# A change to a kernel

A Trainium2 kernel in raw Bass. Each change is traced through the code before it is run; then its result is given, and at the end why.

## The inputs

From the reference program:

~~~python
kernel_name = 'mk_xattn_seq_d1_seqx_r2_80a393'
~~~

The reference program's inputs, by name, type and shape:

~~~text
x: float32 [16, 512, 512]
ctx_1024: float32 [16, 512, 512]
L0_xattn_Wq: float32 [512, 512]
L0_xattn_bq: float32 [512]
L0_xattn_Wk: float32 [512, 512]
L0_xattn_bk: float32 [512]
L0_xattn_Wv: float32 [512, 512]
L0_xattn_bv: float32 [512]
L0_xattn_Wo: float32 [512, 512]
L0_xattn_bo: float32 [512]
L0_xattn_ln1_g: float32 [512]
L0_xattn_ln1_b: float32 [512]
L0_xattn_W1: float32 [512, 2048]
L0_xattn_b1: float32 [2048]
L0_xattn_W2: float32 [2048, 512]
L0_xattn_b2: float32 [512]
L0_xattn_ln2_g: float32 [512]
L0_xattn_ln2_b: float32 [512]
~~~

## The kernel

This version passes the check below. Parts that the changes do not touch are left out, as marked.

~~~python
import numpy as np
import concourse.bass as bass
from concourse import mybir
from contextlib import ExitStack
F32 = mybir.dt.float32
F32R = mybir.dt.float32r
BF16 = mybir.dt.bfloat16
U32 = mybir.dt.uint32
F16 = mybir.dt.float16
ALU = mybir.AluOpType
ACT = mybir.ActivationFunctionType
AX_X = mybir.AxisListType.X
P = 128
HEADS = 16
MASKED = -1e30
LN_EPS = 1e-5
# ... lines 17 to 22 stand in the diff
        self.n, self.parity = n, n % 2
def due(window, slot, slots, items, first, span=1):
    for back in range(BACK + 1):
        k = slot + slots * back - first
        if 0 <= k < span and 0 <= window - back < items:
            yield Item(window - back), k
def after_first(steps):
    return [(item, k) for item, k in steps if item.n]
def wait_for(eng, sem, per, item, c):
    if per * item.n + c > 0:
        eng.wait_ge(sem, per * item.n + c)
def side_by_side(first, second, start, pace):
    at = 0
    for _ in first:
        at += 1
        if at > start and (at - start) % pace == 0:
            next(second)
    for _ in second:
        pass
class Bounds:
    def __init__(self, nc, stack, w1, w2, b1, g1, be1):
        def sb(name, shape, dt=F32):
# ... lines 45 to 51 stand in the diff
            at = b1_cols + n * norm_cols
# ... lines 53 to 73 stand in the diff
    GROUPS = HEADS // 4
    HD = D // HEADS
    QT = S // P
    VW = 3 * HD + 2
    SLOTS = 12 * GROUPS
    SCALE = float(HD) ** -0.5
    PROB_BIAS = PROB_BITS * float(np.log(2.0))
    assert D == S == 512 and HD == 32 and B % 2 == 0 and B > BACK
# ... lines 82 to 92 left out
             ("k", 2), ("q", 2), ("k", 3), ("q", 3)]
    KQ_INDEX = {u: n for n, u in enumerate(u for u in UNITS if u[0] != "v")}
    GROUP_READY = {t: OUT + 4 * UNITS.index(("q", t)) + 1 for t in range(GROUPS)}
# ... lines 96 to 103 stand in the diff
    ST_UNITS = [((0, 0),), ((1, 0), (3, 3 * P)), ((2, 0),)]
    ST_WIDTH = [4 * P, 4 * P, 2 * P]
    FIRST = ("v", "c", "k", "q")
    FIRST_SPLITS = {at: [(w, j) for j in range(KT)] for w, at in (("k", LIN + 1), ("q", LIN + 5))}
    FIRST_TURN = [("v", j // 2) if j % 2 == 0 else ("c", j // 2) for j in range(2 * KT)]
    SHARED_MOVES = 2
    NCHUNK = 2 * KT
    CONSTS = 5 + 6 + 3 + 2
    RAW = KT
    PROBS = 4
    def sem(name):
        return stack.enter_context(nc.semaphore(name))
    with ExitStack() as held:
        def sb(name, shape, dt):
            return held.enter_context(nc.sbuf_tensor(name, shape, dt))
        with ExitStack() as place:
            place.enter_context(nc.sbuf_tensor("first_at", [P, 4, KT, S], F32))
# ... lines 121 to 126 left out
        W = {w: sb(f"w{w}", [P, 2, KT, D], F32R) for w in "vkq"}
        raw = sb("raw", [P, RAW, D], F32)
# ... lines 129 to 136 left out
        bias = {"k": sb("bk", [P, GROUPS], F32), "q": sb("bq", [P, GROUPS], F32)}
# ... lines 138 to 142 left out
        lin_ps = held.enter_context(nc.psum_tensor("lin_ps", [P, 2, 512], F32))
        max_ps = held.enter_context(nc.psum_tensor("max_ps", [P, 2, 512], F32))
        st_ps = held.enter_context(nc.psum_tensor("st_ps", [P, 2, 512], F32))
# ... lines 146 to 150 left out
    raw_loaded = [sem(f"raw_loaded{i}") for i in range(RAW)]
    hi_done = sem("hi_done")
    lo_done = sem("lo_done")
# ... lines 154 to 166 left out
    st_done = sem("st_done")
    exp_done = sem("exp_done")
    pl_done = sem("pl_done")
    pv_done = sem("pv_done")
    o_step = sem("o_step")
    o_out = sem("o_out")
    def chunk_of(kind, j):
        return {"c": 3 * KT, "x": 4 * KT}[kind] + j
# ... lines 175 to 178 left out
        for kind, j in chunks:
# ... lines 180 to 183 left out
        for part in range(3):
# ... lines 185 to 188 left out
    def sync(sp):
        sources = {"v": weights["v"], "c": cT[0], "k": weights["k"], "q": weights["q"]}
        for kind, j in FIRST_TURN + [(k, j) for k in "kq" for j in range(KT)]:
# ... lines 192 to 194 left out
            if (kind, j) == ("k", KT - 1):
                for w in "kq":
                    sp.dma_start(bias[w][:, :], biases[w]).then_inc(const_loaded, 16)
        for j in range(KT):
            sp.dma_start(raw[:, j, :], xT[0, j * P:(j + 1) * P, :]).then_inc(raw_loaded[j], 16)
# ... lines 200 to 202 left out
        for src, at in bounds.small_at:
            sp.dma_start(bounds.small[:, at], src).then_inc(bounds.small_loaded, 16)
        def source(a, item, j):
            return a[item.n, j * P:(j + 1) * P, :]
# ... lines 207 to 216 stand in the diff
                    sp.wait_ge(bounds.spread, 16)
                    sp.dma_start(raw[:, 0, :], bounds.rows.rearrange("p c -> (p c)").rearrange("(a n) -> a n", a=1)
                                 .to_broadcast([P, 4 * P])).then_inc(bounds.gathered, 16)
                for t in range(GROUPS):
                    for item, _ in due(window, s, SLOTS, B, GROUP_READY[t]):
                        wait_for(sp, lin_out, len(UNITS), item, UNITS.index(("q", t)) + 1)
                        wait_for(sp, st_done, SLOTS, item, 12 * t + 12 - SLOTS)
                        for n, (dst, src) in enumerate(heads_moves(t)):
                            if item.n == 0 and t < SHARED_MOVES and n % 2:
                                continue
                            sp.dma_start(dst, src).then_inc(heads_loaded[t], 16)
                if (window, s) == (B, FIRST_LOADS):
                    sp.wait_ge(lin_step, SLOTS * (B - 1) + 4 * UNITS.index(("v", QT - 1)) + 4)
                    for i in range(2):
                        sp.wait_ge(stored[i], 32 * GROUPS // 2)
# ... lines 232 to 235 left out
                for j in range(KT):
                    for item, _ in after_first(due(window, s, SLOTS, B, CTX_LOAD + j)):
                        src = source(cT, item, j)
# ... lines 239 to 244 stand in the diff
                        wait_for(sp, lo_done, NCHUNK, item, chunk_of("c", j) + 1)
                        sp.dma_start(raw[:, j, :], src).then_inc(raw_loaded[j], 16)
                for t in range(GROUPS):
                    for item, _ in due(window, s, SLOTS, B, PV_AT + 12 * t + 14):
                        f = t * P
                        dst = ctx_rows[item.n * S:(item.n + 1) * S, f:f + P]
                        dst = dst.rearrange("(q p) n -> p q n", p=P)
                        src = onorm[:, t % 2, :, :, :].rearrange("p q h d -> p q (h d)")
                        wait_for(sp, o_out, HEADS, item, 4 * t + 4)
                        sp.dma_start(dst[1:P, 0, :], src[1:P, 0, :]).then_inc(stored[t % 2], 16)
                        sp.dma_start(dst[:, 1:QT, :], src[:, 1:QT, :]).then_inc(stored[t % 2], 16)
# ... lines 256 to 264 left out
    def gpsimd(pool):
# ... lines 266 to 288 left out
        for window in range(B + BACK):
            for s in range(SLOTS):
                for item, k in due(window, s, SLOTS, B, ST_AT, SLOTS):
                    w = ST_WIDTH[k % 3]
                    wait_for(pool, exp_done, SLOTS, item, k + 1)
# ... lines 294 to 299 stand in the diff
            wait_for(act, raw_loaded[j], 48 if j < SCANS else 32, item, 16 if kind == "x" else 0)
            act.activation(acts[kind][:, 0, j, :], raw[:, j, :], ACT.Copy).then_inc(hi_done, 1)
        def split_first(n, loaded, src, parts):
            act.wait_ge(loaded, 16)
            act.activation(parts[:, 0, :], src, ACT.Copy).then_inc(hi_done, 1)
        first_split(FIRST_TURN, split_first)
        for window in range(B + BACK):
            for s in range(SLOTS):
# ... lines 308 to 343 left out
                for item, k in due(window, s, SLOTS, B, ST_AT, SLOTS):
# ... lines 345 to 348 left out
                    act.activation(probs[:, k % PROBS, 0:w], st_ps[:, k % 2, 0:w], ACT.Exp, bias=PROB_BIAS,
                                   scale=SCALE)
                    act.activation(prob_hi[:, k % 4, 0:w], st_ps[:, k % 2, 0:w], ACT.Exp, bias=PROB_BIAS,
                                   scale=SCALE
                                   ).then_inc(exp_done, 1)
                yield
    def vector(dve):
# ... lines 356 to 364 left out
        def scales(dve):
            w1, w2, b1, norm = (bounds.top[:, n:n + 1] for n in range(4))
            value, power, scale, evac = bounds.value, bounds.power, bounds.scale, bounds.evac
            dve.wait_ge(bounds.kept, B + 1)
            dve.tensor_scalar(value[:, 0:2], bounds.top[:, 0:2], 1e-12, None, ALU.max).then_inc(bounds.step, 1)
            dve.tensor_scalar(value[:, 2:3], norm, NORM_BOUND, 1e-12, ALU.mult, ALU.max).then_inc(bounds.step, 1)
            dve.tensor_scalar(evac[:, 0:1], norm, 2.0 * D, None, ALU.mult).then_inc(bounds.step, 1)
            dve.wait_ge(bounds.step, 3)
            dve.scalar_tensor_tensor(out=value[:, 3:4], in0=w1, scalar=evac[:, 0:1], in1=b1,
                                     op0=ALU.mult, op1=ALU.add).then_inc(bounds.step, 1)
            dve.wait_ge(bounds.step, 4)
            dve.tensor_scalar(value[:, 3:4], value[:, 3:4], 1e-12, None, ALU.max).then_inc(bounds.step, 1)
            dve.wait_ge(bounds.step, 5)
            dve.tensor_scalar(power[:, :].bitcast(U32), value[:, :].bitcast(U32), 0x7F800000, None, ALU.bitwise_and
                              ).then_inc(bounds.step, 1)
# ... lines 380 to 393 stand in the diff
                    first_split(FIRST_SPLITS.get(s, []), split_first)
                if (window, s) == (0, SLOTS - 1):
                    dve.wait_ge(bounds.small_loaded, 16 * len(bounds.small_at))
                    for column, at in ((2, bounds.b1_part), (3, bounds.norm_part)):
                        dve.tensor_reduce(bounds.top[:, column:column + 1], bounds.small[:, at], AX_X, ALU.max,
                                          apply_absolute_value=True).then_inc(bounds.seen, 1)
                for item, _ in due(window, s, SLOTS, B, SCAN_LOOK):
# ... lines 401 to 412 stand in the diff
                    dve.tensor_reduce(bounds.top[:, :], raw[:, 0, :].rearrange("p (r c) -> p c r", c=4), AX_X, ALU.max
                                      ).then_inc(bounds.kept, 1)
                    scales(dve)
                for h in range(HEADS):
                    t, i = h // 4, h % 4
                    o = o_ps[:, h % 2, 0:QT * VW].rearrange("p (q w) -> p q w", w=VW)
                    for item, _ in due(window, s, SLOTS, B, PV_AT + 3 * h + 3):
                        wait_for(dve, pv_done, SLOTS, item, 3 * h + 3)
# ... lines 421 to 499 left out
    def tensor(pe):
# ... lines 501 to 560 left out
        def values(window, s):
            for item, k in due(window, s, SLOTS, B, PV_AT, SLOTS):
# ... lines 563 to 568 left out
                for m, (kt, at) in enumerate(ST_UNITS[c]):
                    for q in range(kt, QT):
# ... lines 571 to 575 left out
                        last = pe.matmul(o[:, HD:3 * HD + 1], prob_lo[:, k % 4, col:col + P],
                                         v[:, HD:3 * HD + 1], start=False, stop=(c == 2),
                                         skip_group_check=True)
                last.then_inc(pv_done, 1)
        def masks(window, s, opens):
            for item, k in due(window, s, SLOTS, B, ST_AT, SLOTS):
                unit = ST_UNITS[k % 3]
                tiles = st_ps[:, k % 2, :].rearrange("p (c n) -> p c n", n=P)[:, 0:KT:unit[-1][1] // P or KT, :]
                if opens:
                    wait_for(pe, exp_done, SLOTS, item, k + 1 - 2)
                last = pe.matmul(tiles, identb[:, :], mask_k[:, 0:len(unit), :] if k % 3 else mask_k0[:, :, :],
# ... lines 587 to 589 left out
        for window in range(B + BACK):
# ... lines 591 to 604 left out
    programs = Programs(sync, gpsimd, scalar, vector, tensor)
    programs.full_slots = SLOTS * B
    programs.row_stores = 32 * GROUPS // 2
# ... lines 608 to 615 stand in the diff
    programs.o_read = (o_out, HEADS * B)
    return programs
class Programs:
# ... lines 619 to 622 left out
class Early:
    def __init__(self, nc, stack, d):
        self.RAW, self.U = 4, 2
        with ExitStack() as place:
            def sb(name, shape, dt=F32):
                return place.enter_context(nc.sbuf_tensor(name, shape, dt))
# ... lines 629 to 635 left out
        self.raw_loaded = [stack.enter_context(nc.semaphore(f"w_loaded{i}")) for i in range(self.RAW)]
        self.o_loaded = [stack.enter_context(nc.semaphore(f"o_loaded{u}")) for u in range(self.U)]
        self.x_loaded = stack.enter_context(nc.semaphore("x_loaded"))
# ... lines 639 to 641 left out
    def load_blocks(self, sp, u, rows, loaded):
        for b in range(P // 32):
            src = rows.rearrange("(a t) (j b f) -> b t j a f", t=32, f=32, b=P // 32)[b]
            dst = self.o_in[32 * b:32 * b + 32, u, :].rearrange("t (j a f) -> t j a f", f=32, a=P // 32)
# ... lines 646 to 650 left out
    def load_first(self, sp, ctx_rows, x, wo, columns):
        T = self.U * P
# ... lines 653 to 655 left out
        for tile, src in columns:
            sp.dma_start(tile[:, :], src).then_inc(self.columns_loaded, 16)
    def load_vectors(self, sp, vectors):
        for names, loaded in ((FRONT_VECTORS, self.front_loaded), (BACK_VECTORS, self.back_loaded)):
            for v in names:
                src = vectors[v].rearrange("(a n) -> a n", a=1)
                sp.dma_start(self.vec[v][:, :], src.to_broadcast([P, src.shape[1]])).then_inc(loaded, 16)
def feed(nc, stack, ctx_rows, x, wo, w1, w2, b1c, bvc, early, out, bounds, before):
    N, D = x.shape
    FF = w1.shape[1]
    KT, FT = D // P, FF // P
    U = early.U
    T = U * P
    CHUNKS = N // T
    SLOTS = FT
    assert early.RAW == KT
    assert D == 512 and FT == 16 and N % T == 0 and CHUNKS % 2 == 0 and CHUNKS > BACK
    LOAD = 0
    ADD_BO = 2
    OTR = 2
    PROJ = 5
    RES = 7
# ... lines 678 to 690 stand in the diff
    raw_loaded, o_loaded, x_loaded = early.raw_loaded, early.o_loaded, early.x_loaded
    front_loaded, back_loaded = early.front_loaded, early.back_loaded
    x1_rows = nc.dram_tensor("x1_rows", [T, D], F32, kind="Internal").ap()
    with ExitStack() as held:
        def sb(name, shape, dt=F32):
            return held.enter_context(nc.sbuf_tensor(name, shape, dt))
# ... lines 697 to 703 stand in the diff
        W1 = sb("W1", [P, 2, KT, FF], F16)
        x1_halves = sb("x1_halves", [P, 2, 2, KT, T], F16)
# ... lines 706 to 717 stand in the diff
        gate = sb("gate", [P, 2, 1])
        sd = sb("sd", [P, 2, U])
        ve = sb("ve", [P, 2, U])
# ... lines 721 to 727 stand in the diff
    bv_hi = sem("bv_hi")
    bv_lo = sem("bv_lo")
    bv_done = sem("bv_done")
# ... lines 731 to 743 left out
    ln_sd = [sem("ln1_sd"), sem("ln2_sd")]
    ln_scaled = [sem("ln1_scaled"), sem("ln2_scaled")]
    ln_out = [sem("ln1_out"), sem("ln2_out")]
# ... lines 747 to 777 stand in the diff
        def token_rows(a, item):
            return a[item.n * T:(item.n + 1) * T, :]
        for window in range(CHUNKS + BACK):
            for s in range(SLOTS):
                for item, _ in after_first(due(window, s, SLOTS, CHUNKS, LOAD)):
# ... lines 783 to 785 left out
                    for i in range(2):
                        sp.wait_ge(early.stored[i], before.row_stores * (item.n // 2 + 1))
# ... lines 788 to 801 left out
                for item, _ in due(window, s, SLOTS, CHUNKS, STORE):
                    dst = token_rows(out, item).rearrange("(u p) n -> p u n", p=P)
# ... lines 804 to 807 left out
    def gpsimd(pool):
        for window in range(CHUNKS + BACK):
            for s in range(SLOTS):
                for u in range(U):
                    if (window, s) == (0, BV_AT + 2 + u):
                        pool.wait_ge(x_loaded, 16)
                        pool.wait_ge(bo_step, 3)
                        pool.tensor_tensor(x_in[:, u, :], x_in[:, u, :], (vec["bo"] if u else bo_row0)[:, :], ALU.add
                                           ).then_inc(bo_added, 1)
                    for item, _ in after_first(due(window, s, SLOTS, CHUNKS, ADD_BO + u)):
                        wait_for(pool, x_loaded, 16, item, 16)
                        added = vec["bo"] if u or item.parity else bo_row0
                        pool.tensor_tensor(x_in[:, u, :], x_in[:, u, :], added[:, :], ALU.add
                                           ).then_inc(bo_added, 1)
                    for item, _ in due(window, s, SLOTS, CHUNKS, X1_TURN + u):
                        wait_for(pool, x1_stored[u], 16, item, 16)
                        if item.n == 0:
# ... lines 825 to 830 stand in the diff
            wait_for(act, ln_var[norm], 1, item, 1)
            act.activation(sd[:, norm, :], ve[:, norm, :], ACT.Sqrt).then_inc(ln_sd[norm], 1)
        for window in range(CHUNKS + BACK):
            for s in range(SLOTS):
                for kind, at in ((0, OTR), (1, X1_TURN)):
                    for u in range(U):
                        for item, _ in due(window, s, SLOTS, CHUNKS, at + (1 + 2 * u, u)[kind]):
                            n = U * kind + u
                            both = turned[:, item.parity, :, :, u * P:(u + 1) * P]
# ... lines 840 to 846 left out
                            else:
                                wait_for(act, ctx_turned, U, item, u + 1)
                                if item.n == 0 and u == 0:
                                    act.wait_ge(*before.outputs_staged)
# ... lines 851 to 853 left out
                            act.activation(both[:, 0, :, :], block_turned[:, :, :], ACT.Copy).then_inc(turned_hi, 1)
                if (window, s) == (0, OTR + 1):
                    act.wait_ge(early.columns_loaded, 32)
                    act.activation(bv_parts[:, 0, :, :], bvc[:, :].unsqueeze(2).to_broadcast([P, KT, P]), ACT.Copy
                                   ).then_inc(bv_hi, 1)
                for n in weights_due(window, s):
                    act.wait_ge(raw_loaded[n % RAW], 16 * (n // RAW + 1))
# ... lines 861 to 873 stand in the diff
                for item, _ in due(window, s, SLOTS, CHUNKS, RES2 + 1):
                    root(1, item)
# ... lines 876 to 889 stand in the diff
            dve.bn_stats(stats[:, norm, u, :], tile).then_inc(ln_step[norm], 1)
        def variance(norm, item, tiles):
            wait_for(dve, ln_step[norm], LNS, item, U)
# ... lines 893 to 896 left out
            dve.tensor_scalar(ve[:, norm, :], mv[:, norm, :, 1], LN_EPS, None, ALU.add).then_inc(ln_var[norm], 1)
            for u, tile in enumerate(tiles):
# ... lines 899 to 901 left out
        def normalise(norm, item, tiles):
# ... lines 903 to 914 left out
            for u, tile in enumerate(tiles):
                wait_for(dve, ln_scaled[norm], U, item, u + 1)
                dve.scalar_tensor_tensor(out=tile, in0=tile, scalar=z[:, u:u + 1],
                                         in1=vec[f"be{norm + 1}"][:, :], op0=ALU.mult, op1=ALU.add
                                         ).then_inc(ln_out[norm], 1)
        for window in range(CHUNKS + BACK):
            for s in range(SLOTS):
                if (window, s) == (0, OTR):
                    dve.wait_ge(*before.v_read)
# ... lines 924 to 930 stand in the diff
                    dve.wait_ge(bo_step, 1)
                    dve.tensor_copy(bo_row0[0:1, :], vec["bo"][0:1, :]).then_inc(bo_step, 1)
                    dve.wait_ge(bo_step, 2)
                    dve.tensor_tensor(vec["bo"][:, :], front[:, 1, :], vec["bo"][:, :], ALU.add
                                      ).then_inc(bo_step, 1)
                for kind, at in ((0, OTR), (1, X1_TURN)):
                    for u in range(U):
                        for item, _ in due(window, s, SLOTS, CHUNKS, at + (2 * u, u)[kind]):
# ... lines 939 to 943 left out
                for kind, at in ((0, OTR), (1, X1_TURN)):
                    for u in range(U):
                        for item, _ in due(window, s, SLOTS, CHUNKS, at + (1 + 2 * u, u)[kind]):
                            n = U * kind + u
                            wait_for(dve, turned_hi, 2 * U, item, n + 1)
                            if kind:
                                both = x1_halves[:, item.parity, :, :, u * P:(u + 1) * P]
                                dve.scalar_tensor_tensor(out=both[:, 1, :, :], in0=block_turned[:, :, :],
                                                         scalar=scale_x1, in1=both[:, 0, :, :], op0=ALU.mult,
                                                         op1=ALU.subtract).then_inc(turned_lo, 1)
                                continue
                            both = turned[:, item.parity, :, :, u * P:(u + 1) * P]
                            dve.tensor_tensor(both[:, 1, :, :], block_turned[:, :, :], both[:, 0, :, :], ALU.subtract
                                              ).then_inc(turned_lo, 1)
                if (window, s) == (0, OTR + 1):
                    dve.wait_ge(bv_hi, 1)
                    dve.tensor_tensor(bv_parts[:, 1, :, :], bvc[:, :].unsqueeze(2).to_broadcast([P, KT, P]),
# ... lines 961 to 979 stand in the diff
                        statistics(0, item, u, tile)
                        if u == U - 1:
# ... lines 982 to 1006 stand in the diff
            for s in range(SLOTS):
                if (window, s) == (0, BV_AT):
                    pe.wait_ge(bv_lo, 1)
                    pe.wait_ge(*before.lin_read)
                    pe.wait_ge(w_lo, KT)
                    for j in range(KT):
                        for m, (aa, aw) in enumerate(((0, 0), (0, 1), (1, 0))):
                            last = pe.matmul(front[:, 1, :], bv_parts[:, aa, j, :], Wo[:, aw, j, :],
                                             start=(j == 0 and m == 0), stop=(j == KT - 1 and m == 2))
                    last.then_inc(bv_done, 1)
                for u in range(U):
                    for item, half in due(window, s, SLOTS, CHUNKS, PROJ + 2 * u, 2):
# ... lines 1019 to 1025 left out
                        for j in range(half * KT // 2, (half + 1) * KT // 2):
                            for m, (aa, aw) in enumerate(((0, 0), (0, 1), (1, 0))):
                                last = pe.matmul(front[:, u, :], turned[:, item.parity, aa, j, u * P:(u + 1) * P],
# ... lines 1029 to 1032 left out
                for item, f in due(window, s, SLOTS, CHUNKS, FFN1, FT):
                    if f == 0:
                        wait_for(pe, turned_lo, 2 * U, item, 2 * U)
                    if item.n == 0:
                        pe.wait_ge(w_lo, w1_chunks(f))
                        if f == 0:
                            pe.wait_ge(*before.max_read)
                    wait_for(pe, h_out, FT, item, f + 1 - 2)
                    for j in range(KT):
                        for m, (aw, aa) in enumerate(((0, 0), (0, 1), (1, 0))):
                            last = pe.matmul(h_ps[:, f % 2, 0:T], W1[:, aw, j, f * P:(f + 1) * P],
# ... lines 1044 to 1062 stand in the diff
INPUTS = ["xT", "cT", "x", "Wq", "Wk", "Wv", "Wo", "W1", "W2", "bq", "bk", "bv", "b1",
          "bo", "g1", "be1", "b2", "g2", "be2"]
FEED_AFTER = 38
FEED_PACE = 2
def build(nc, a, out):
    tokens, d = a["x"].shape
    ctx_rows = nc.dram_tensor("ctx_rows", [tokens, d], F32, kind="Internal").ap()
    vectors = {v: a[v] for v in FRONT_VECTORS + BACK_VECTORS}
    with ExitStack() as stack:
        bounds = Bounds(nc, stack, a["W1"], a["W2"], a["b1"], a["g1"], a["be1"])
# ... lines 1073 to 1120 left out
~~~

## The check

Each version is built for the chip and then run in the instruction-level simulator with its race detector on. The run must end, and the outputs must be finite and agree with the reference within bounds. A version can fail by a data race, a semaphore race, a deadlock, NaN or inf, wrong values, a read of memory that it has not written, or a refusal by the build. The simulator fills memory that was never written with NaN and refuses most reads of bytes that still belong to an earlier tile.

## Change 1, to the kernel above

~~~diff
--- before.py
+++ after.py
@@ -17,6 +17,7 @@
 PROB_BITS = 10
 NORM_BOUND = 24.0
 HALF_TOP = 16384.0
+SUM_TOP = 8192.0
 BACK = 2
 class Item:
     def __init__(self, n):
@@ -45,7 +46,9 @@
             return stack.enter_context(nc.sbuf_tensor(name, shape, dt))
         def sem(name):
             return stack.enter_context(nc.semaphore(name))
-        self.large = [w1.rearrange("r (c n) -> (r c) n", n=512), w2.rearrange("r (c n) -> (r c) n", n=512)]
+        self.w1, self.w2 = (w.rearrange("r (c n) -> (r c) n", n=512) for w in (w1, w2))
+        self.pairs = w2.shape[0] // (2 * P)
+        self.mixed_w2 = nc.dram_tensor("mixed_w2", [P, self.pairs, 7, 256], F32, kind="Internal").ap()
         b1_cols, norm_cols = b1.shape[1], g1.shape[0] // P
         self.small_at = [(b1, slice(0, b1_cols))]
         for n, v in enumerate((g1, be1)):
@@ -53,21 +56,29 @@
             self.small_at.append((v.rearrange("(p n) -> p n", p=P), slice(at, at + norm_cols)))
         self.b1_part, self.norm_part = slice(0, b1_cols), slice(b1_cols, b1_cols + 2 * norm_cols)
         self.small = sb("scan_small", [P, b1_cols + 2 * norm_cols])
-        self.part = sb("scan_part", [P, 2])
+        self.part = sb("scan_part", [P, 1])
         self.top = sb("scan_top", [P, 4])
         self.value = sb("scale_value", [P, 4])
         self.power = sb("scale_power", [P, 4])
         self.scale = sb("scale", [P, 4])
         self.evac = sb("scale_evac", [P, 4])
+        self.less = sb("scale_less", [P, 1])
         self.rows = nc.dram_tensor("scan_rows", [P, 4], F32, kind="Internal").ap()
         self.cleared = sem("scan_cleared")
         self.small_loaded = sem("scan_small_loaded")
         self.seen = sem("scan_seen")
+        self.mixed = sem("w2_mixed")
+        self.mix_stored = sem("w2_mix_stored")
         self.kept = sem("scan_kept")
         self.spread = sem("scan_spread")
         self.gathered = sem("scan_gathered")
         self.step = sem("scale_step")
         self.ready = sem("scales_ready")
+    def tiles(self, step):
+        w, k = (self.w2, step) if step < self.pairs else (self.w1, step - self.pairs)
+        return [w[(2 * k + n) * P:(2 * k + n + 1) * P, :] for n in (1, 0)]
+    def column(self, step):
+        return 1 if step < self.pairs else 0
 def attention(nc, stack, xT, cT, weights, biases, ctx_rows, stored, load_first, load_vectors, bounds):
     B, D, S = xT.shape
     KT = D // P
@@ -96,8 +107,11 @@
     FIRST_LOADS = LIN + 4 * UNITS.index(("v", QT - 1)) + 5 - SLOTS
     VECTOR_LOADS = GROUP_READY[GROUPS - 1] - SLOTS + 1
     SCAN_LOAD = 44
-    SCAN_LOOK = SLOTS + 6
-    SCANS = len(bounds.large)
+    SCAN_LOOK = SLOTS + 3
+    SUMS = SLOTS + 1
+    DIFFS = SLOTS + 4
+    MIX_STORE = SLOTS + 7
+    SCANS = 2
     MAX_UNITS = [(0, (0, 1, 2, 3)), (1, (0, 1)), (1, (2, 3)), (2, (0,)), (2, (1,)), (2, (2,)), (2, (3,)),
                  (3, (0,)), (3, (1,)), (3, (2,)), (3, (3,))]
     NMAX = len(MAX_UNITS)
@@ -207,10 +221,16 @@
         for window in range(B + BACK):
             for s in range(SLOTS):
                 for item, _ in due(window, s, SLOTS, B, SCAN_LOAD):
-                    for n in range(SCANS):
-                        src = bounds.large[n][item.n * P:(item.n + 1) * P, :]
+                    for n, src in enumerate(bounds.tiles(item.n)):
                         wait_for(sp, lo_done, NCHUNK, item, chunk_of("x", n) + 1)
                         sp.dma_start(raw[:, n, :], src).then_inc(raw_loaded[n], 16)
+                for item, _ in due(window, s, SLOTS, B, MIX_STORE):
+                    if item.n < bounds.pairs:
+                        blocks = raw[:, :, :].rearrange("p i (h n) -> p (i h) n", n=256)
+                        wait_for(sp, bounds.mixed, 4, item, 4)
+                        for at, src in ((slice(0, 2), blocks[:, 0:4:3, :]), (slice(2, 4), blocks[:, 1:3, :]),
+                                        (slice(4, 7), blocks[:, 4:7, :])):
+                            sp.dma_start(bounds.mixed_w2[:, item.n, at, :], src).then_inc(bounds.mix_stored, 16)
                 if (window, s) == (B, SCAN_LOOK - SLOTS + 2):
                     sp.wait_ge(bounds.kept, B)
                     sp.dma_start(bounds.rows, bounds.top[:, :]).then_inc(bounds.spread, 16)
@@ -239,6 +259,8 @@
                         wait_for(sp, lo_done, NCHUNK, item, chunk_of("x", j) + 1 - NCHUNK)
                         if j < SCANS:
                             wait_for(sp, bounds.seen, SCANS, item, 2)
+                        if item.n <= bounds.pairs:
+                            wait_for(sp, bounds.mix_stored, 48, item, 0)
                         sp.dma_start(raw[:, j, :], src).then_inc(raw_loaded[j], 16)
                     for item, _ in after_first(due(window, s, SLOTS, B, X_LOAD + 2 * j)):
                         src = source(xT, item, j)
@@ -294,6 +316,25 @@
                     wait_for(pool, pv_done, SLOTS, item, k + 1 - 4)
                     pool.tensor_tensor(prob_lo[:, k % 4, 0:w], probs[:, k % PROBS, 0:w],
                                        prob_hi[:, k % 4, 0:w], ALU.subtract).then_inc(pl_done, 1)
+                for item, n in due(window, s, SLOTS, B, SUMS, 2):
+                    if item.n < bounds.pairs:
+                        b = raw[:, :, :].rearrange("p i (h n) -> p (i h) n", n=256)
+                        for i in range(SCANS):
+                            wait_for(pool, raw_loaded[i], 48, item, 32)
+                        wait_for(pool, lo_done, NCHUNK, item, chunk_of("x", KT - 1) + 1)
+                        if n == 0:
+                            pool.tensor_tensor(b[:, 4:6, :], b[:, 0:3:2, :], b[:, 1:4:2, :], ALU.add
+                                               ).then_inc(bounds.mixed, 1)
+                        else:
+                            pool.tensor_tensor(b[:, 6, :], b[:, 1, :], b[:, 2, :], ALU.add).then_inc(bounds.mixed, 1)
+                for item, n in due(window, s, SLOTS, B, DIFFS, 2):
+                    if item.n < bounds.pairs:
+                        b = raw[:, :, :].rearrange("p i (h n) -> p (i h) n", n=256)
+                        wait_for(pool, bounds.seen, SCANS, item, SCANS + 2)
+                        wait_for(pool, bounds.mixed, 4, item, 2)
+                        out, less = ((0, 2), (3, 1))[n]
+                        pool.tensor_tensor(b[:, out, :], b[:, out, :], b[:, less, :], ALU.subtract
+                                           ).then_inc(bounds.mixed, 1)
                 yield
     def scalar(act):
         def split(item, kind, j):
@@ -380,14 +421,16 @@
             dve.wait_ge(bounds.step, 6)
             dve.reciprocal(scale[:, :], power[:, :]).then_inc(bounds.step, 1)
             dve.wait_ge(bounds.step, 7)
-            dve.tensor_scalar(scale[:, :], scale[:, :], HALF_TOP, None, ALU.mult).then_inc(bounds.step, 1)
-            dve.wait_ge(bounds.step, 8)
+            dve.tensor_scalar(scale[:, 0:4:2], scale[:, 0:4:2], HALF_TOP, None, ALU.mult).then_inc(bounds.step, 1)
+            dve.tensor_scalar(scale[:, 1:4:2], scale[:, 1:4:2], SUM_TOP, None, ALU.mult).then_inc(bounds.step, 1)
+            dve.wait_ge(bounds.step, 9)
             dve.tensor_tensor(evac[:, 0:1], scale[:, 0:1], scale[:, 2:3], ALU.mult).then_inc(bounds.step, 1)
             dve.tensor_tensor(evac[:, 1:2], scale[:, 1:2], scale[:, 3:4], ALU.mult).then_inc(bounds.step, 1)
-            dve.wait_ge(bounds.step, 10)
+            dve.wait_ge(bounds.step, 11)
             dve.reciprocal(evac[:, 2:4], evac[:, 0:2]).then_inc(bounds.step, 1)
-            dve.wait_ge(bounds.step, 11)
+            dve.wait_ge(bounds.step, 12)
             dve.tensor_tensor(evac[:, 0:1], evac[:, 2:3], scale[:, 3:4], ALU.mult).then_inc(bounds.ready, 1)
+            dve.tensor_scalar(bounds.less[:, :], evac[:, 3:4], -1.0, None, ALU.mult).then_inc(bounds.ready, 1)
         for window in range(B + BACK):
             for s in range(SLOTS):
                 if window == 0:
@@ -401,12 +444,12 @@
                     for n in range(SCANS):
                         wait_for(dve, raw_loaded[n], 48, item, 32)
                     wait_for(dve, bounds.kept, 1, item, 0)
-                    dve.tensor_reduce(bounds.part[:, :], raw[:, 0:SCANS, :], AX_X, ALU.max,
+                    dve.tensor_reduce(bounds.part[:, :], raw[:, 0:SCANS, :].rearrange("p i n -> p (i n)"), AX_X, ALU.max,
                                       apply_absolute_value=True).then_inc(bounds.seen, SCANS)
                     wait_for(dve, bounds.seen, SCANS, item, SCANS + 2)
                     if item.n == 0:
                         dve.wait_ge(bounds.cleared, 1)
-                    top = bounds.top[:, 0:SCANS]
+                    top = bounds.top[:, bounds.column(item.n):bounds.column(item.n) + 1]
                     dve.tensor_tensor(top, top, bounds.part[:, :], ALU.max).then_inc(bounds.kept, 1)
                 if (window, s) == (B, SCAN_LOOK - SLOTS + 10):
                     dve.wait_ge(bounds.gathered, 16)
@@ -608,8 +651,8 @@
     programs.inputs_read = (lin_step, SLOTS * B)
     programs.outputs_staged = (heads_loaded[GROUPS - 1], 192 * B)
     programs.v_read = (pv_done, SLOTS * (B - 1))
-    programs.first_heads_read = (st_done, SLOTS * (B - 1) + SLOTS // 2)
-    programs.heads_read = (st_done, SLOTS * (B - 1) + 3 * SLOTS // 4)
+    programs.heads_read = [(st_done, SLOTS * (B - 1) + 12 * (t + 1)) for t in range(GROUPS)]
+    programs.probs_read = (pv_done, SLOTS * B)
     programs.lin_read = (lin_out, len(UNITS) * B)
     programs.max_read = (max_read, NMAX * GROUPS * B)
     programs.st_read = (exp_done, SLOTS * B)
@@ -678,13 +721,16 @@
     NORM1 = 10
     X1_TURN = 14
     FFN1 = 16
-    FFN2 = FFN1 + 4
+    FFN2 = FFN1 + 6
     RES2 = FFN2 + FT
     STORE = RES2 + 4
     W1Q = FF // 512
     RAW = early.RAW
-    HS = 8
-    HF = 4
+    PAIRS = FT // 2
+    PRODUCTS = 7
+    HALVES = ((0, 1, 2, 3), (4, 5, 6))
+    HS = 4
+    HF = 2
     def sem(name):
         return stack.enter_context(nc.semaphore(name))
     raw, o_in, x_in, vec = early.raw, early.o_in, early.x_in, early.vec
@@ -697,7 +743,8 @@
         def skip(name, nbytes):
             sb(name, [P, nbytes], mybir.dt.uint8)
         Wo = sb("Wo", [P, 2, KT, D], F32R)
-        skip("at_vectors", 16384)
+        skip("at_vectors", 12288)
+        y = sb("y", [P, U, D])
         turned = sb("turned", [P, 2, 2, KT, T], F32R)
         skip("over_probs", 16384)
         skip("at_early", 16384)
@@ -706,12 +753,11 @@
         x1 = sb("x1", [P, 2, U, D])
         block_turned = sb("block_turned", [P, KT, P])
         bo_row0 = sb("bo_row0", [P, D])
-        skip("over_V", 25088 - 12288 + 2048)
-        W2 = sb("W2", [P, 2, FT, D], F16)
-        hs = sb("hs", [P, HS, 2, T], F16)
-        hf = sb("hf", [P, HF, T])
-        y = sb("y", [P, U, D])
-        skip("over_rest", 16384 + 9216)
+        hs = sb("hs", [P, HS, 2, PRODUCTS, P], F16)
+        skip("over_V", 25088 - 12288 + 2048 - 14336)
+        hf = sb("hf", [P, HF, PRODUCTS + 2, P])
+        W2 = sb("W2", [P, PAIRS, 2, PRODUCTS, 256], F16)
+        skip("over_rest", 65536 + 9216 - 9216 - 57344)
         b1s = sb("b1s", [P, FT])
         stats = sb("stats", [P, 2, U, 6])
         mv = sb("mv", [P, 2, U, 2])
@@ -721,7 +767,7 @@
         rs = sb("rs", [P, 2, 3, U])
         front = held.enter_context(nc.psum_tensor("front", [P, 2, 512], F32))
         h_ps = held.enter_context(nc.psum_tensor("h_ps", [P, 2, 512], F32))
-        acc = held.enter_context(nc.psum_tensor("acc", [P, 2, U, 512], F32))
+        acc = held.enter_context(nc.psum_tensor("acc", [P, 4, 512], F32))
     w_hi = sem("w_hi")
     w_lo = sem("w_lo")
     b1_scaled = sem("b1_scaled")
@@ -747,31 +793,53 @@
     b2_added = sem("b2_added")
     h_done = sem("h_done")
     h_out = sem("h_out")
+    h_mixed = sem("h_mixed")
+    h_hi = sem("h_hi")
     h_lo = sem("h_lo")
     ffn_done = sem("ffn_done")
-    y_done = sem("y_done")
+    y_part = sem("y_part")
     y_stored = sem("y_stored")
-    chunks = [(wo.rearrange("(k p) n -> k p n", p=P)[j], Wo[:, :, j, :]) for j in range(KT)]
-    for q in range(W1Q):
-        chunks += [(w1[j * P:(j + 1) * P, q * 512:(q + 1) * 512], W1[:, :, j, q * 512:(q + 1) * 512])
-                   for j in range(KT)]
-        chunks += [(w2.rearrange("(k p) n -> k p n", p=P)[f], W2[:, :, f, :])
-                   for f in range(q * FT // W1Q, (q + 1) * FT // W1Q)]
+    wo_chunks = [(wo.rearrange("(k p) n -> k p n", p=P)[j], Wo[:, :, j, :]) for j in range(KT)]
+    w1_at = [(w1[j * P:(j + 1) * P, q * 512:(q + 1) * 512], W1[:, :, j, q * 512:(q + 1) * 512])
+             for q in range(W1Q) for j in range(KT)]
+    mixed = bounds.mixed_w2.rearrange("p a m n -> p (a m n)")
+    blocks = W2[:, :, :, :, :].rearrange("p a h m n -> p (a h m) n")
+    w2_at = []
+    for c in range(PAIRS * PRODUCTS // 2):
+        at, end = (2 * PRODUCTS * (g // PRODUCTS) + g % PRODUCTS for g in (2 * c, 2 * c + 1))
+        parts = [blocks[:, n + at:n + end + 1:end - at, :] for n in (0, PRODUCTS)]
+        w2_at.append((mixed[:, c * 512:(c + 1) * 512], parts))
+    order = [("w1", n) for n in range(8)] + [("w2", n) for n in range(4)] + [("w1", n) for n in range(8, 12)]
+    order += [("w2", n) for n in range(4, 11)] + [("w1", n) for n in range(12, 16)]
+    order += [("w2", n) for n in range(11, len(w2_at))]
+    chunks = wo_chunks + [{"w1": w1_at, "w2": w2_at}[w][n] for w, n in order]
     def w1_chunks(f):
-        q = f // (FT // W1Q)
-        return KT + q * (KT + FT // W1Q) + KT
-    def w2_chunks(f):
-        return w1_chunks(f) + f % (FT // W1Q) + 1
+        return KT + order.index(("w1", 4 * (f // (FT // W1Q)) + KT - 1)) + 1
+    def w2_chunks(p):
+        return KT + order.index(("w2", (PRODUCTS * (p + 1) - 1) // 2)) + 1
+    def heads_group(n):
+        last = 2 * n + 1
+        end = 9216 + 7168 * (last // PRODUCTS) + 512 * (PRODUCTS + last % PRODUCTS + 1)
+        return min((end - 1) // 16384, 3)
     def split_slot(n):
-        return n if n < KT else PROJ + (n - KT) * 3 // 4
+        return n if n < KT else PROJ + (n - KT) * 2 // 3
+    def part_of(n, part):
+        if n >= KT and order[n - KT][0] == "w2":
+            return chunks[n][1][part]
+        return chunks[n][1][:, part, :]
+    def raw_of(n):
+        if n >= KT and order[n - KT][0] == "w2":
+            return raw[:, n % RAW, :].rearrange("p (h n) -> p h n", h=2)
+        return raw[:, n % RAW, :]
     def weights_due(window, slot):
-        if window < BACK:
+        if window <= BACK:
             return [n for n in range(len(chunks)) if split_slot(n) == slot + SLOTS * window]
         return []
     LNS = 2 * U + 5
     scale_w1, scale_w2, scale_x1, scale_h = (bounds.scale[:, n:n + 1] for n in range(4))
-    h_evac, y_evac = bounds.evac[:, 0:1], bounds.evac[:, 3:4]
-    weight_scale = [None] * KT + ([scale_w1] * KT + [scale_w2] * (FT // W1Q)) * W1Q
+    h_evac, y_evac, y_less = bounds.evac[:, 0:1], bounds.evac[:, 3:4], bounds.less[:, 0:1]
+    weight_scale = [None] * KT + [{"w1": scale_w1, "w2": scale_w2}[w] for w, _ in order]
+    acc_products = acc[:, :, :].rearrange("p b (h n) -> p (b h) n", h=2)
     BV_AT = PROJ - 1
     bv_parts = turned[:, 1, :, :, 0:P]
     def sync(sp):
@@ -825,6 +893,15 @@
                             pool.wait_ge(back_loaded, 16 * len(BACK_VECTORS))
                         t = x1[:, item.parity, u, :]
                         pool.tensor_tensor(t, t, vec["b2"][:, :], ALU.add).then_inc(b2_added, 1)
+                for item, k in due(window, s, SLOTS, CHUNKS, FFN1 + 2, FT):
+                    if k % 2 == 0:
+                        p = k // 2
+                        h = hf[:, p % HF, :, :]
+                        wait_for(pool, h_out, FT, item, 2 * p + 2)
+                        pool.tensor_tensor(h[:, 3:5, :], h[:, 2:9:6, :], h[:, 0:2, :], ALU.add).then_inc(h_mixed, 1)
+                        pool.tensor_tensor(h[:, 5:7, :], h[:, 0:9:8, :], h[:, 1:3, :], ALU.subtract
+                                           ).then_inc(h_mixed, 1)
+                        pool.tensor_tensor(h[:, 7, :], h[:, 1, :], h[:, 2, :], ALU.add).then_inc(h_mixed, 1)
                 yield
     def scalar(act):
         def root(norm, item):
@@ -861,13 +938,15 @@
                     if n == 0:
                         act.wait_ge(*before.inputs_read)
                     if n == KT:
-                        act.wait_ge(bounds.ready, 1)
-                    if n == 2 * KT:
-                        act.wait_ge(*before.first_heads_read)
+                        act.wait_ge(bounds.ready, 2)
+                    if n >= KT and order[n - KT][0] == "w2":
+                        act.wait_ge(*before.heads_read[heads_group(order[n - KT][1])])
+                    if n == len(chunks) - 1:
+                        act.wait_ge(*before.o_read)
                     if n < KT:
-                        act.activation(chunks[n][1][:, 0, :], raw[:, n % RAW, :], ACT.Copy).then_inc(w_hi, 1)
+                        act.activation(part_of(n, 0), raw[:, n % RAW, :], ACT.Copy).then_inc(w_hi, 1)
                     else:
-                        act.activation(chunks[n][1][:, 0, :], raw[:, n % RAW, :], ACT.Copy, scale=weight_scale[n]
+                        act.activation(part_of(n, 0), raw_of(n), ACT.Copy, scale=weight_scale[n]
                                        ).then_inc(w_hi, 1)
                 for item, _ in due(window, s, SLOTS, CHUNKS, NORM1):
                     root(0, item)
@@ -876,14 +955,22 @@
                 for item, f in due(window, s, SLOTS, CHUNKS, FFN1, FT):
                     if item.n == 0 and f == 0:
                         act.wait_ge(b1_scaled, 1)
-                        act.wait_ge(*before.heads_read)
+                        act.wait_ge(*before.heads_read[0])
+                    p = f // 2
                     wait_for(act, h_done, FT, item, f + 1)
-                    wait_for(act, h_lo, FT, item, f + 1 - HF)
-                    wait_for(act, ffn_done, FT, item, f + 1 - HS)
-                    act.activation(hf[:, f % HF, :], h_ps[:, f % 2, 0:T], ACT.Relu,
-                                   bias=b1s[:, f:f + 1], scale=h_evac)
-                    act.activation(hs[:, f % HS, 0, :], h_ps[:, f % 2, 0:T], ACT.Relu,
+                    wait_for(act, h_lo, PAIRS, item, p + 1 - HF)
+                    to = hf[:, p % HF, 0:2, :] if f % 2 else hf[:, p % HF, 2:9:6, :]
+                    act.activation(to, h_ps[:, f % 2, 0:T].rearrange("p (u n) -> p u n", u=U), ACT.Relu,
                                    bias=b1s[:, f:f + 1], scale=h_evac).then_inc(h_out, 1)
+                for item, k in due(window, s, SLOTS, CHUNKS, FFN1 + 3, FT):
+                    if k % 2 == 0:
+                        p = k // 2
+                        if item.n == 0 and p == 0:
+                            act.wait_ge(*before.probs_read)
+                        wait_for(act, h_mixed, 3 * PAIRS, item, 3 * p + 3)
+                        wait_for(act, ffn_done, FT, item, 2 * (p + 1 - HS))
+                        act.activation(hs[:, p % HS, 0, :, :], hf[:, p % HF, 1:1 + PRODUCTS, :], ACT.Copy
+                                       ).then_inc(h_hi, 1)
                 yield
     def vector(dve):
         def statistics(norm, item, u, tile):
@@ -924,7 +1011,7 @@
                 if (window, s) == (0, BV_AT + 1):
                     dve.wait_ge(front_loaded, 16 * len(FRONT_VECTORS))
                     dve.wait_ge(early.columns_loaded, 32)
-                    dve.wait_ge(bounds.ready, 1)
+                    dve.wait_ge(bounds.ready, 2)
                     dve.tensor_scalar(b1s[:, :], b1c[:, :], scale_h, None, ALU.mult).then_inc(b1_scaled, 1)
                     dve.wait_ge(bv_done, 1)
                     dve.tensor_tensor(bo_row0[:, :], front[:, 1, :], vec["bo"][:, :], ALU.add).then_inc(bo_step, 1)
@@ -961,19 +1048,18 @@
                                       bv_parts[:, 0, :, :], ALU.subtract).then_inc(bv_lo, 1)
                 for n in weights_due(window, s):
                     dve.wait_ge(w_hi, n + 1)
-                    dst = chunks[n][1]
                     if n < KT:
-                        dve.tensor_tensor(dst[:, 1, :], raw[:, n % RAW, :], dst[:, 0, :], ALU.subtract
+                        dve.tensor_tensor(part_of(n, 1), raw[:, n % RAW, :], part_of(n, 0), ALU.subtract
                                           ).then_inc(w_lo, 1)
                     else:
-                        dve.scalar_tensor_tensor(out=dst[:, 1, :], in0=raw[:, n % RAW, :], scalar=weight_scale[n],
-                                                 in1=dst[:, 0, :], op0=ALU.mult, op1=ALU.subtract
+                        dve.scalar_tensor_tensor(out=part_of(n, 1), in0=raw_of(n), scalar=weight_scale[n],
+                                                 in1=part_of(n, 0), op0=ALU.mult, op1=ALU.subtract
                                                  ).then_inc(w_lo, 1)
                 for u in range(U):
                     for item, _ in due(window, s, SLOTS, CHUNKS, RES + 2 * u):
                         wait_for(dve, proj_done, U, item, u + 1)
                         wait_for(dve, bo_added, U, item, u + 1)
-                        wait_for(dve, y_done, U, item, -U)
+                        wait_for(dve, y_part, 6, item, -6)
                         tile = x1[:, item.parity, u, :]
                         dve.tensor_tensor(tile, front[:, u, :], x_in[:, u, :], ALU.add).then_inc(res_done, 1)
                         wait_for(dve, res_done, U, item, u + 1)
@@ -982,25 +1068,43 @@
                             variance(0, item, [x1[:, item.parity, v, :] for v in range(U)])
                 for item, _ in due(window, s, SLOTS, CHUNKS, NORM1):
                     normalise(0, item, [x1[:, item.parity, u, :] for u in range(U)])
+                for item, _ in due(window, s, SLOTS, CHUNKS, RES2 - 1):
+                    whole, product = y[:, :, :].rearrange("p u (h n) -> p (u h) n", h=2), acc_products
+                    wait_for(dve, ffn_done, FT, item, FT - 1)
+                    wait_for(dve, y_stored, 16, item, 0)
+                    for u in range(U):
+                        wait_for(dve, b2_added, U, item, u + 1)
+                        dve.scalar_tensor_tensor(out=y[:, u, :], in0=acc[:, 0, :], scalar=y_evac,
+                                                 in1=x1[:, item.parity, u, :], op0=ALU.mult, op1=ALU.add
+                                                 ).then_inc(y_part, 1)
+                    wait_for(dve, y_part, 6, item, 2)
+                    for at, factor in ((slice(1, 3), y_evac), (slice(0, 4, 3), y_less)):
+                        dve.scalar_tensor_tensor(out=whole[:, at, :], in0=product[:, 2:4, :], scalar=factor,
+                                                 in1=whole[:, at, :], op0=ALU.mult, op1=ALU.add).then_inc(y_part, 1)
                 for item, _ in due(window, s, SLOTS, CHUNKS, RES2):
                     if item.n == 0:
                         dve.wait_ge(back_loaded, 16 * len(BACK_VECTORS))
+                    diagonal = y[:, :, :].rearrange("p u (h n) -> p (u h) n", h=2)[:, 0:4:3, :]
+                    wait_for(dve, ffn_done, FT, item, FT)
+                    wait_for(dve, y_part, 6, item, 4)
+                    dve.scalar_tensor_tensor(out=diagonal, in0=acc_products[:, 4:6, :], scalar=y_evac,
+                                             in1=diagonal, op0=ALU.mult, op1=ALU.add).then_inc(y_part, 1)
+                    wait_for(dve, y_part, 6, item, 5)
+                    dve.scalar_tensor_tensor(out=diagonal, in0=acc_products[:, 6, :].unsqueeze(1).to_broadcast([P, 2, 256]),
+                                             scalar=y_evac, in1=diagonal, op0=ALU.mult, op1=ALU.add
+                                             ).then_inc(y_part, 1)
+                    wait_for(dve, y_part, 6, item, 6)
                     for u in range(U):
-                        wait_for(dve, ffn_done, FT, item, FT)
-                        wait_for(dve, b2_added, U, item, u + 1)
-                        wait_for(dve, y_stored, 16, item, 0)
-                        dve.scalar_tensor_tensor(out=y[:, u, :], in0=acc[:, item.parity, u, :], scalar=y_evac,
-                                                 in1=x1[:, item.parity, u, :], op0=ALU.mult, op1=ALU.add
-                                                 ).then_inc(y_done, 1)
-                        wait_for(dve, y_done, U, item, u + 1)
                         statistics(1, item, u, y[:, u, :])
                     variance(1, item, [y[:, u, :] for u in range(U)])
                 for item, _ in due(window, s, SLOTS, CHUNKS, RES2 + 1):
                     normalise(1, item, [y[:, u, :] for u in range(U)])
-                for item, f in due(window, s, SLOTS, CHUNKS, FFN1 + 1, FT):
-                    wait_for(dve, h_out, FT, item, f + 1)
-                    dve.tensor_tensor(hs[:, f % HS, 1, :], hf[:, f % HF, :], hs[:, f % HS, 0, :], ALU.subtract
-                                      ).then_inc(h_lo, 1)
+                for item, k in due(window, s, SLOTS, CHUNKS, FFN1 + 3, FT):
+                    if k % 2 == 0:
+                        p = k // 2
+                        wait_for(dve, h_hi, PAIRS, item, p + 1)
+                        dve.tensor_tensor(hs[:, p % HS, 1, :, :], hf[:, p % HF, 1:1 + PRODUCTS, :],
+                                          hs[:, p % HS, 0, :, :], ALU.subtract).then_inc(h_lo, 1)
                 yield
     def tensor(pe):
         for window in range(CHUNKS + BACK):
@@ -1044,19 +1148,21 @@
                                              x1_halves[:, item.parity, aa, j, :], start=(j == 0 and m == 0),
                                              stop=(j == KT - 1 and m == 2))
                     last.then_inc(h_done, 1)
-                for item, f in due(window, s, SLOTS, CHUNKS, FFN2, FT):
-                    if f == 0:
-                        wait_for(pe, y_done, U, item, -U)
-                    if f == 0 and item.n < 2:
-                        pe.wait_ge(*(before.st_read, before.o_read)[item.n])
-                    if item.n == 0:
-                        pe.wait_ge(w_lo, w2_chunks(f))
-                    wait_for(pe, h_lo, FT, item, f + 1)
-                    for u in range(U):
+                for item, k in due(window, s, SLOTS, CHUNKS, FFN2, FT):
+                    p, half = k // 2, k % 2
+                    if p == 0:
+                        wait_for(pe, y_part, 6, item, (4, 6)[half] - 6)
+                        if item.n == 0:
+                            pe.wait_ge(*(before.st_read, before.o_read)[half])
+                    if item.n == 0 and half == 0:
+                        pe.wait_ge(w_lo, w2_chunks(p))
+                    if half == 0:
+                        wait_for(pe, h_lo, PAIRS, item, p + 1)
+                    for n in HALVES[half]:
                         for m, (aa, aw) in enumerate(((0, 0), (0, 1), (1, 0))):
-                            last = pe.matmul(acc[:, item.parity, u, :], hs[:, f % HS, aa, u * P:(u + 1) * P],
-                                             W2[:, aw, f, :], start=(f == 0 and m == 0),
-                                             stop=(f == FT - 1 and m == 2))
+                            last = pe.matmul(acc_products[:, n, :], hs[:, p % HS, aa, n, :], W2[:, p, aw, n, :],
+                                             start=(p == 0 and m == 0 and n % 2 == 0),
+                                             stop=(p == PAIRS - 1 and m == 2), skip_group_check=True)
                     last.then_inc(ffn_done, 1)
                 yield
     return Programs(sync, gpsimd, scalar, vector, tensor)
~~~

### Trace

1. Hunks in order.
 - `SUM_TOP` 8192.
 - `Bounds`: `mixed_w2` DRAM [128, pairs, 7, 256], `part` [P,1], `less`, semaphores `mixed`, `mix_stored`, helpers `tiles`, `column`.
 - Slots: `SCAN_LOOK` +6 to +3, `SUMS` +1, `DIFFS` +4, `MIX_STORE` +7.
 - `sync`: new scan source, three stores per item, a `mix_stored` wait before raw reloads.
 - Pool: sums and differences in `raw`. `scales`: two scale constants, `ready` now reaches 2. DVE scan: one column per step.
 - `heads_read` becomes a list; `probs_read` is new.
 - `feed`: `FFN2` +6, layout of `y`, `hs`, `hf`, `W2`; `acc` single-buffered; chunk order, `part_of`, `raw_of`; Pool mixing, ACT copy, DVE combination, PE seven products.

2. Is the algebra right? `tiles` loads `n in (1, 0)`, so raw blocks 0..3 are B21, B22, B11, B12. Sums: b4 = B21+B22, b5 = B11+B12, b6 = B22+B11. Differences: b0 = B21-B11, b3 = B12-B22. The stores give m0..m6 = B21-B11, B12-B22, B22, B11, B21+B22, B11+B12, B11+B22.
 For `hf`, odd f writes 0,1 = A12, A22; even f writes `2:9:6`, that is 2 and 8 = A11, A21. Pool: h3 = A11+A12, h4 = A21+A22, h5 = A12-A22, h6 = A21-A11, h7 = A22+A11. Entries 1..7 then pair as A22, A11, A11+A12, A21+A22, A12-A22, A21-A11, A11+A22: the seven Strassen factors in matching order.

3. Does the output combine them correctly? Bank 0 (m0, m1) goes into both rows: C11, C21 get A22(B21-B11); C12, C22 get A11(B12-B22). `slice(1, 3)` adds m2 to C12 and m3 to C21; `slice(0, 4, 3)` with `y_less` subtracts them from C11 and C22. The diagonal gets m4, m5, then m6 twice. All four Strassen sums are complete.

4. Does fp16 overflow? A scaled single value is below 2·8192 = 16384, a sum below 32768, under the fp16 limit. Columns 1 and 3 (w2, h) get `SUM_TOP`. Step counts: 7, then two increments to 9, two to 11, one to 12; `less` reads evac column 3 after 12. Consistent. `column` sends steps 0..7 to w2's column and 8..15 to w1's.

5. Raw buffer ordering, item 0. The scan fills raw 0 and 1. Pool sums wait `raw_loaded` 32 and `lo_done` for the last x chunk, 16+3+1 = 20, so raw 2 and 3 have been consumed. Differences wait `seen` 2·0+4: two from the small parts plus `SCANS`. So the reduction has read the unmodified blocks, and `mixed` 2 says the sums have. Stores wait `mixed` 4. Reload for item 1 waits `mix_stored` 48 = three DMAs of 16; item 8 waits 384, covering item 7. These waits are full totals with no later store in flight.
 Could SP wait on a store behind itself? That needs `CTX_LOAD` below slot 7; its value is left out. In a shared slot the stores precede the loads.
 The feed's reads of `mixed_w2` ride the same SP stream after the 384 wait, so DRAM contents are complete.

6. Bytes after `bo_row0`. Old: 14848+32768+8192+4096+4096+25600 = 89600. New: hs 14336, skip 512, hf 9216, W2 57344, skip 8192: 89600. `y` is 4096, and 12288+4096 equals the old 16384 skip. `y` lies past 12288 bytes, which is six 2048-byte vectors; the early layout itself is left out.

7. Overlap with the attention heads. `hf` takes the first 9216 bytes, group 0, guarded by `heads_read[0]`. Chunk 0 ends at 9216+512·9 = 13824, group 0; chunk 3 (last product 7) ends at 20480, group 1; chunk 10 (product 21) at 34816, group 2; chunk 27 at 66560, capped at 3, plus `o_read` on the last chunk. Only the low part of chunk 27 passes 65536. What sits there is left out. `hs` waits `probs_read`, all PV steps; it runs past V, and the neighbour is left out too.

8. Chunk indices. 4+16+28 = 48 chunks; order has 8+4+4+7+4+17 = 44. A crossing chunk, g = 6 and 7: at 6, end 14, slice 6:15:8 picks 6 and 14; low part 13:22:8 picks 13, 21. The last: 110:112 within 112. `raw_of` gives [P,2,256], matching. Last split slot is 5+43·2//3 = 33, inside `window <= BACK`. PE needs pair 7 at slot 36; pair 0 needs chunk 3, n = 15, slot 12, against 22; W1's last quarter has slot 22 against 28.

9. PSUM. `start` is set only for p = 0, m = 0, even n. Product 0 clears bank 0's bits, as the Trainium skill describes for a `first_mm` zero region; product 1 then finds clear bits and overwrites. Products 2/3, 4/5 and 6 likewise. No second start hits an open bank within an item.
 Item n half 0 waits `y_part` 6n-2, meaning item n-1's first four combines, the readers of banks 0 and 1. Half 1 waits 6n, covering banks 2 and 3. DVE reads banks 0 and 1 at `ffn_done` 16n+15, after pair 7's half 0, while PE writes banks 2 and 3. No shared bank. Item 0 waits `st_read`, then `o_read`. Each combine has one PSUM tensor input.

10. Recycling. `hf`: relu of pair p waits `h_lo` 8n+p-1, so pair p-2 is finished. `hs`: copy waits `ffn_done` 16n+2(p-3), so pair p-4 is finished. Slots for pair 0: relu 16/17, Pool 18, ACT/DVE 19, PE 22; pair 4's copy at 27 needs PE slot 23. No backward dependency. `y_part` has 2+2+1+1 = 6, with waits at 2, 4, 5, 6 closing each DVE read-after-write. RES for item n at slot 7 needs item n-2's RES2 at 38-32 = 6. `y_stored` 16n is met at relative slot 26, before 37.

11. Can ACT's `probs_read` wait at feed slot 19 block attention work queued behind it? The interleave start and `PV_AT` are left out. PE's first dependence on later ACT work in the feed is slot 22. The older `st_done` +36 stood at slot 16, now group 2 comes at slot 19. Nothing printed shows a cycle.

12. Weighing: algebra, counts, bytes and bank ordering all agree. The riskiest new access is `acc` without parity, closed by `wait_for(pe, y_part, 6, item, (4, 6)[half] - 6)`. What remains is a possible deadlock in unseen slot constants, or an unseen neighbour of `hs` or `W2`. The forecast is a pass.

Verdict before the run: it passes the check (chance of passing: 75 in 100).

### Result

The version passed the check.

## Why change 1 passed

A near version deadlocked:

~~~text
DeadlockException: Deadlock detected!
simulate(): machine quiescent with 17 timeline(s) still parked — deadlock:
  core 0 I-11881: parked on SemWait { wait: SyncWait { sync_type: semaphore, id: 201, ant_name: Some("h_done"), wait_mode: sem_ge_imm, wait_value: Some(22), wait_reg: None }, receive_overhead_ns: 4 }
  core 0 I-20137: parked on SemWait { wait: SyncWait { sync_type: semaphore, id: 206, ant_name: Some("ffn_done"), wait_mode: sem_ge_imm, wait_value: Some(15), wait_reg: None }, receive_overhead_ns: 11 }
[cut]
~~~

From that version to this one:

~~~diff
--- before.py
+++ after.py
@@ -833,5 +833,5 @@
         return raw[:, n % RAW, :]
     def weights_due(window, slot):
-        if window < BACK:
+        if window <= BACK:
             return [n for n in range(len(chunks)) if split_slot(n) == slot + SLOTS * window]
         return []
~~~

The place most easily broken is the tail of the weight schedule. There are 4 + 16 + 28 = 48 chunks, and `split_slot(n)` returns `PROJ + (n - KT) * 2 // 3` past the first four. Chunk 44 lands on slot 31; chunks 45, 46 and 47 land on 32, 33 and 33, in window 2. `if window <= BACK:` with `BACK = 2` admits that window.

In the near version `if window < BACK:` returns an empty list there, so ACT and DVE never split the last three chunks and `w_lo` ends at 45. Pair 6 needs `w2_chunks(6)` = 45 and runs. Pair 7 needs 48, so PE would wait for ever in `pe.wait_ge(w_lo, w2_chunks(p))` at slot 36.

The message fits. Seven pairs give `ffn_done` 14, and DVE's first combine waits for 15. At slot 36 PE has already issued item 1's f = 4 (`h_done` 21); f = 5 at slot 37 never comes, so the wait for 22 is likely ACT's relu. PE's own wait is not in the printed part. The deciding rule comes from the code: every chunk's slot must fall in a window that the guard admits. The run of this version shows no deadlock.

The trace in hindsight. The forecast was right. Step 8 decided it: it counted 48 chunks, put the last split at slot 33 "inside `window <= BACK`", and set that before PE's need at slot 36. Recounted: 43·2//3 = 28, plus 5 is 33; the last W1 quarter ends at slot 22 against 28. The algebra, the 89600-byte sums, the `y_part` counts and the `heads_group` ends also recount.



Step 5 (the feed's loads on SP, `CTX_LOAD`), step 6 (the early layout), step 7 (neighbours of `hs` and of the last 1024 bytes of `W2`) and step 11 (the interleave) rested on left-out lines. The pass settles those doubts for the simulator only; a chip was not run.

To carry over. When a change alters the number of weight chunks or the formula that spreads them over slots, compute the last chunk's slot and check that the window guard still admits it, then compare the final semaphore count with the largest wait.
